# A change to a kernel

A Trainium2 kernel in raw Bass. Each change is traced through the code before it is run; then its result is given, and at the end why.

## The inputs

From the reference program:

~~~python
kernel_name = 'mk_flamingo_gated_d1_seqx_r4_7ec5dc'
~~~

The reference program's inputs, by name, type and shape:

~~~text
x: float32 [32, 112, 256]
ctx_512: float32 [32, 375, 128]
g_xattn: float32 [1]
g_ffn: float32 [1]
L0_xattn_Wq: float32 [256, 256]
L0_xattn_bq: float32 [256]
L0_xattn_Wk: float32 [128, 256]
L0_xattn_bk: float32 [256]
L0_xattn_Wv: float32 [128, 256]
L0_xattn_bv: float32 [256]
L0_xattn_Wo: float32 [256, 256]
L0_xattn_bo: float32 [256]
L0_ffn_Wg: float32 [256, 8]
L0_ffn_W1: float32 [8, 256, 1024]
L0_ffn_b1: float32 [8, 1024]
L0_ffn_W2: float32 [8, 1024, 256]
L0_ffn_b2: float32 [8, 256]
~~~

## The kernel

This version passes the check below. Parts that the changes do not touch are left out, as marked.

~~~python
import concourse.bass as bass
from concourse import mybir
from collections import namedtuple
from contextlib import ExitStack
F32 = mybir.dt.float32
F32R = mybir.dt.float32r
BF16 = mybir.dt.bfloat16
I32 = mybir.dt.int32
ALU = mybir.AluOpType
ACT = mybir.ActivationFunctionType
AXX = mybir.AxisListType.X
B, LQ, D = 32, 112, 256
LK, C = 375, 128
H, DK = 16, 16
NE, FF = 8, 1024
TOK = B * LQ
CAP = TOK * 2 // NE
NG = CAP // 128
EPS = 1e-5
# ... lines 20 to 29 left out
def wait_alone(eng, sem, count, passed):
    wait(eng, sem, count)
    if not isinstance(count, int):
        eng.sem_inc(passed, 1)
class Sems:
    def __init__(self, nc, ctx, stage):
        self.nc, self.ctx, self.stage, self.made = nc, ctx, stage, {}
    def __call__(self, name):
        if name not in self.made:
            self.made[name] = self.ctx.enter_context(self.nc.semaphore(f"{self.stage}_{name}"))
        return self.made[name]
def attention(nc, T, w, x, ctx_in, x1_out, xn_out):
    with ExitStack() as ctx:
        sem = Sems(nc, ctx, "a")
        def sb(name, shape, dt=F32):
            return ctx.enter_context(nc.sbuf_tensor("a_" + name, shape, dt))
        def banks(name, n=2):
            return [ctx.enter_context(nc.psum_tensor(f"a_{name}{i}", [128, 512], F32)) for i in range(n)]
# ... lines 48 to 51 left out
        wo, wg = sb("wo", [128, 2, D]), sb("wg", [128, 2, NE])
# ... lines 53 to 62 left out
        qp = sb("qp", [128, 3, B // 2, 2, 2 * LQ], BF16)
        kp = [sb(f"kp{i}", [128, 3, 2, KPAD], BF16) for i in range(2)]
        kst = [sb(f"kst{i}", [ROWS + 2, H, KPAD], BF16) for i in range(4)]
        V = [sb(f"V{i}", [128, 3, H, VW]) for i in range(2)]
# ... lines 67 to 82 left out
        pT = banks("pT")
        pS = banks("pS")
        pM = banks("pM")
        pO, pK = banks("pO", 1)[0], banks("pK", 1)[0]
# ... lines 87 to 111 left out
        FIRST, LAST, G = -1, B + 2, B // 4
# ... lines 113 to 116 left out
        def live(b):
            return 0 <= b < B
# ... lines 119 to 131 left out
        def x_copies(eng, g):
            for k in range(2):
# ... lines 134 to 136 left out
                else:
                    eng.activation(xnT[:, k, :], pT[k][:, 0:4 * LQ], ACT.Copy).then_inc(xnt_copied, 1)
        block = ctx.enter_context(nc.Block())
        @block.sync
        def _(sp):
# ... lines 142 to 212 left out
            for p in range(2):
                sp.wait_ge(stored[p], B // 2 * 32)
        @block.scalar
        def _(act):
# ... lines 217 to 219 left out
            def q_piece(g, k, t):
                act.wait_ge(q_ready[t], 3 * g + k + 1)
                act.activation(q_part(k, g, t), by_pair(pQ[t]), ACT.Identity, bias=bq[:, t:t + 1])\
# ... lines 223 to 236 left out
            def k_part(b, t, part):
# ... lines 238 to 242 left out
                act.activation(kp[b % 2][:, part, t, 0:LK], k_bank(b, t)[:, 0:LK], ACT.Identity, bias=bk[:, t:t + 1])\
                   .then_inc(k_cut[t], 1)
            def ct_copy(b):
                act.wait_ge(ct_ready, b + 1)
                act.activation(cT[b % 4][:], pM[1][:, 0:LK], ACT.Copy).then_inc(ct_copied, 1)
            def m_copy(b):
                act.wait_ge(mt_ready, b + 1)
                wait(act, mrow_loaded[(b - 1) % 2], 16 * ((b - 1) // 2 + 1))
                act.activation(mT[:], pM[1][0:2 * H, 0:LQ // 2].bitcast(BF16), ACT.Copy).then_inc(mt_copied, 1)
            def values(b, nth):
# ... lines 253 to 255 left out
                for c in ((0, 1) if nth == 0 else (2,)):
                    n = KCH[c][1]
                    src = v_bank(b, nth)[0:n, c % 2 * D:(c % 2 + 1) * D]
                    ins = act.activation(V[b % 2][0:n, c, :, 0:DK], src.rearrange("p (h w) -> p h w", h=H), ACT.Copy)
                ins.then_inc(v_copied, 1)
            root(0)
            act.wait_ge(bq_loaded, 16)
            act.activation(bq[:], bq_raw[:], ACT.Copy, scale=float(DK) ** -0.5).then_inc(bq_ready, 1)
            root(1)
            act.wait_ge(bq_ready, 1)
            for j in range(G):
# ... lines 267 to 275 left out
                if kb is not None:
# ... lines 277 to 281 left out
                if kb is not None:
# ... lines 283 to 291 left out
                if kb is not None:
# ... lines 293 to 297 left out
            for m in range(FIRST, LAST):
                for u in range(12):
                    if live(m + 1):
                        scores(m + 1, u)
                    if u == 0 and live(m):
                        act.wait_ge(o_ready, m + 1)
                        act.activation(O[:], pO[:, 0:4 * LQ], ACT.Copy).then_inc(o_copied, 1)
                    if u == 0 and live(m + 5):
                        k_part(m + 5, 0, 0)
                    if u == 0 and live(m - 2):
                        act.wait_ge(lg_ready, m - 1)
                        act.activation(T.lg[:, (m - 2) * NE:(m - 1) * NE], pM[0][0:LQ, 0:NE], ACT.Copy).then_inc(lg_copied, 1)
# ... lines 310 to 317 left out
                    if u == 5 and live(m):
                        act.wait_ge(cct_ready, m + 1)
                        act.activation(ccT[:], pM[0][:, 0:2 * LQ], ACT.Copy).then_inc(cct_copied, 1)
# ... lines 321 to 324 left out
                    if u == 8 and live(m - 1):
                        act.wait_ge(xt_ready, m)
                        act.activation(x2T[:], pM[0][:, 0:2 * LQ], ACT.Copy).then_inc(xt_copied, 1)
# ... lines 328 to 333 left out
        def _(dve):
            XS = 12
            def x_statistics(g):
# ... lines 337 to 344 left out
                dve.tensor_scalar(xve[p][:], xmv[p][:, :, 1], EPS, None, ALU.add).then_inc(var_ready, 1)
            def x_scale(g):
# ... lines 347 to 350 left out
                dve.tensor_tensor(xrs[p][:], xy0[:], xy0[:], ALU.mult).then_inc(xs, 1)
                dve.wait_ge(xs, XS * g + 10)
                dve.scalar_tensor_tensor(xrs[p][:], xrs[p][:], -0.5, xve[p][:], ALU.mult, ALU.mult).then_inc(xs, 1)
                dve.wait_ge(xs, XS * g + 11)
                dve.scalar_tensor_tensor(xrs[p][:], xrs[p][:], 1.5, xy0[:], ALU.add, ALU.mult).then_inc(xs, 1)
                dve.wait_ge(xs, XS * g + 12)
                if g > 0:
                    dve.sem_inc(rs_ready, 1)
            def x_norm(g, b):
                dve.tensor_scalar(xin[g % 4][:, b, :], xin[g % 4][:, b, :], xmv[g % 2][:, b, 0:1], xrs[g % 2][:, b:b + 1],
                                  ALU.subtract, ALU.mult).then_inc(xn_dve, 1)
            def q_low(g, t):
                dve.wait_ge(q_ready[t], 3 * g + 3)
                dve.tensor_scalar(q_part(2, g, t), by_pair(pQ[t]), bq[:, t:t + 1], None, ALU.add).then_inc(q_cut[t], 1)
# ... lines 365 to 369 left out
            def max_parts(b):
# ... lines 371 to 374 left out
                dve.tensor_tensor(mm[:, 1, :], nm[:], mm[:, 0, :], ALU.subtract).then_inc(m_split, 1)
# ... lines 376 to 379 left out
            def normalise(b):
                src = by_head
                dve.wait_ge(rd_ready, b + 1)
                dve.tensor_tensor(cc[b % 2][:].rearrange("p (k j w) -> p k j w", k=4, j=4), src[:, :, :, 0:DK],
                                  rd[:].unsqueeze(3).to_broadcast([LQ, 4, 4, DK]), ALU.mult).then_inc(ot_used, 1)
            def residual(b):
# ... lines 386 to 391 left out
                dve.tensor_tensor(xo[:], pM[0][0:LQ, 0:D], bo[:], ALU.add).then_inc(wo_read, 1)
                dve.wait_ge(wo_read, b + 1)
                dve.wait_ge(xb_loaded[p], 16 * (b // 2 + 1))
                dve.scalar_tensor_tensor(xo[:], xo[:], gx[0:LQ], xb[p][:], ALU.mult, ALU.add).then_inc(x1_ready, 1)
                dve.wait_ge(x1_ready, b + 1)
                dve.bn_stats(stats[:], xo[:]).then_inc(ln, 1)
            def layernorm(b, k):
                p, yb = b % 2, y[:].bitcast(I32)
                dve.wait_ge(ln, 14 * b + k + 1)
                if k == 0:
                    ins = dve.bn_aggr(mv[:], stats[:])
                elif k == 1:
                    ins = dve.tensor_scalar(var[:], mv[:, 1:2], EPS, None, ALU.add)
                elif k == 2:
                    ins = dve.tensor_scalar(yb, var[:].bitcast(I32), 1, None, ALU.logical_shift_right)
                elif k == 3:
                    ins = dve.tensor_scalar(yb, yb, -1.0, float(0x5f3759df), ALU.mult, ALU.add)
                elif k == 13:
                    ins = dve.tensor_scalar(x2[p][:], x1[p][:], mv[:, 0:1], y[:], ALU.subtract, ALU.mult)
                elif k % 3 == 1:
                    ins = dve.tensor_tensor(yy[:], y[:], y[:], ALU.mult)
                elif k % 3 == 2:
                    ins = dve.scalar_tensor_tensor(yy[:], yy[:], -0.5, var[:], ALU.mult, ALU.mult)
                else:
                    ins = dve.scalar_tensor_tensor(y[:], yy[:], 1.5, y[:], ALU.add, ALU.mult)
                ins.then_inc(x2_ready if k == 13 else ln, 1)
            x_statistics(0)
            dve.wait_ge(wq_loaded, 16)
            for k in range(2):
                dve.tensor_scalar(wq[:, k].rearrange("p t (d h) -> p t d h", h=8),
                                  wq_raw[:, k].rearrange("p (h t d) -> p t d h", h=8, t=2),
                                  float(DK) ** -0.5, None, ALU.mult).then_inc(wq_ready, 1)
# ... lines 424 to 429 left out
            for j in range(G):
# ... lines 431 to 438 left out
                if j == 0:
# ... lines 440 to 443 left out
                    dve.tensor_copy(bv_wide[:], bv_raw[:].unsqueeze(2).to_broadcast([128, 2, LQ])).then_inc(bv_ready, 1)
# ... lines 445 to 456 left out
                if j == 0:
                    dve.wait_ge(bo_ready, 1)
                    dve.tensor_tensor(bo[:], pK[0:LQ, 0:D], bo[:], ALU.add).then_inc(bo_done, 1)
# ... lines 460 to 495 left out
        def _(pool):
            def x_norm(g):
                p = g % 2
                pool.wait_ge(rs_ready, g)
                for b in range(3):
                    pool.tensor_scalar(xin[g % 4][:, b, :], xin[g % 4][:, b, :], xmv[p][:, b, 0:1], xrs[p][:, b:b + 1],
                                       ALU.subtract, ALU.mult).then_inc(xn_ready, 1)
            def ones(i, g):
                pool.wait_ge(xn_ready, 3 * g)
                pool.memset(kst[i][ROWS:ROWS + 2].bitcast(I32), 0x3F803F80).then_inc(ones_set, 1)
# ... lines 506 to 510 left out
            for t, one in marks:
                pool.affine_select(out=t[:], in_=t[:], compare_op=ALU.not_equal, fill=one, base=0,
# ... lines 513 to 515 left out
            for g in range(1, G):
                x_norm(g)
                if g >= 4:
                    ones(g - 4, g)
# ... lines 520 to 524 left out
        def _(pe):
# ... lines 526 to 548 left out
            def bank_free(m, pieces, u):
                at = [p[0] for p in pieces].index(u)
                for back in range(1, 6 * len(pieces)):
                    steps, k = divmod(at - back, len(pieces))
                    _, sem_, off, per, nth = pieces[k]
                    if live(m + steps + off):
                        pe.wait_ge(sem_, per * (m + steps + off) + nth)
# ... lines 556 to 602 left out
            def ct_transposes(b):
                pe.wait_ge(ctx_loaded[b % 2], 32 * (b // 2 + 1))
                for c, (k0, n) in enumerate(KCH):
# ... lines 606 to 622 left out
            for j in range(G):
# ... lines 624 to 635 left out
                if kb is not None:
# ... lines 637 to 647 left out
                if kb is not None:
# ... lines 649 to 659 left out
                if kb is not None:
# ... lines 661 to 676 left out
                if kb is not None:
# ... lines 678 to 680 left out
            for m in range(FIRST, LAST):
# ... lines 682 to 688 left out
                for u in range(12):
# ... lines 690 to 693 left out
                    if u == 1 and live(m - 2):
# ... lines 695 to 698 left out
                        for k in range(2):
                            last = pe.matmul(pM[0][0:LQ, 0:NE], x2T[:, k * LQ:(k + 1) * LQ], wg[:, k, :], start=(k == 0),
# ... lines 701 to 757 left out
                    if u == 9 and live(m + 6):
                        bank_free(m, B_PIECES, 9)
                        ct_transposes(m + 6)
                    if u == 9:
                        maxima_of(m + 3, 5)
                    if u == 9 and live(m):
                        bank_free(m, A_PIECES, 9)
                        pe.wait_ge(cct_copied, m + 1)
                        for k in range(2):
                            last = pe.matmul(pM[0][0:LQ, 0:D], ccT[:, k * LQ:(k + 1) * LQ], wo[:, k, :], start=(k == 0),
                                             stop=(k == 1))
                        last.then_inc(wo_ready, 1)
                    if u == 10:
                        maxima_of(m + 3, 7)
                    if u == 11 and live(m + 1):
                        for quad in range(1, 4):
                            weighted(m + 1, quad)
class Tiles:
    pass
Weights = namedtuple("Weights", "Wq bq Wk bk Wv bv Wo bo Wg g_xattn g_ffn")
def feed_forward_tiles(nc, T, ctx):
    def sb(name, shape, dt=F32):
        return ctx.enter_context(nc.sbuf_tensor(name, shape, dt))
    T.w1, T.w2 = sb("w1", [128, 2, FF]), sb("w2", [128, 8, D])
    T.w1h, T.w1l = ([sb(f"w1{p}{i}", [128, 2, FF], F32R) for i in range(2)] for p in "hl")
    T.w2hl = [sb(f"w2hl{i}", [128, 8, 2, D], F32R) for i in range(2)]
    T.w2h, T.w2l = ([w[:, :, q] for w in T.w2hl] for q in range(2))
    T.parts, T.place = sb("parts", [LQ, NE, 3, B], BF16), sb("place", [LQ, NE, 2, B])
    T.parts_e, T.place_e = sb("parts_e", [LQ, 3, B], BF16), sb("place_e", [LQ, 2, B])
    T.iota_b, T.iota_g, T.iota_p = sb("iota_b", [LQ, B]), sb("iota_g", [LQ, NG]), sb("iota_p", [LQ, 1])
    T.iota_l = sb("iota_l", [LQ, 128])
    T.hot, T.A = sb("hot", [LQ, B, NG], BF16), sb("A", [LQ, B, 5, NG], BF16)
    T.L = [sb(f"L{i}", [LQ, B // 4, 128], BF16) for i in range(4)]
    T.rt = sb("rt", [128, 5, NG])
    T.idx, T.gate = sb("idx", [128, NG], I32), sb("gate", [128, NG])
    sem = Sems(nc, ctx, "f")
# ... lines 794 to 799 stand in the diff
        ins.then_inc(T.listing, 1)
        dve.wait_ge(T.listing, at(LISTING, k))
    wait(dve, T.l_used, at(4, 0))
    dve.tensor_copy(T.parts_e[:].rearrange("p c b -> p (c b)"),
# ... lines 804 to 809 stand in the diff
       .then_inc(T.listing, 1)
# ... lines 811 to 824 stand in the diff
        k = j * (B // 4) + b
        last = pe.matmul(pR[:, 0:5 * NG], T.L[j][:, b, :], T.A[:, k].rearrange("p c g -> p (c g)"),
                         start=(k == 0), stop=(k == B - 1))
    last.then_inc(T.l_used, 1)
def list_end(dve, T, at, pR):
    def link(k, ins):
        ins.then_inc(T.listing, 1)
        dve.wait_ge(T.listing, at(LISTING, k))
    dve.wait_ge(T.l_used, at(4, 4))
    link(7, dve.tensor_copy(T.rt[:].rearrange("p c g -> p (c g)"), pR[:, 0:5 * NG]))
    wait(dve, T.idx_ready, at(2, 0))
    link(8, dve.scalar_tensor_tensor(T.idx[:], T.rt[:, 0, :], float(LQ), T.rt[:, 4, :], ALU.mult, ALU.add))
    link(9, dve.tensor_tensor(T.gate[:], T.rt[:, 1, :], T.rt[:, 2, :], ALU.add))
    link(10, dve.tensor_tensor(T.gate[:], T.gate[:], T.rt[:, 3, :], ALU.add))
    dve.tensor_scalar(T.gate[:], T.gate[:], T.gf[:], None, ALU.mult).then_inc(T.listing, 1)
def weights_high(act, T, p, at):
    act.wait_ge(T.w_loaded, at(32, 32))
    for k in range(4):
        src, h = ((T.w1, T.w1h[p]) if k < 2 else (T.w2, T.w2h[p]))
        part = (slice(None), k) if k < 2 else (slice(None), slice(4 * (k - 2), 4 * (k - 1)))
        act.activation(h[part], src[part], ACT.Copy).then_inc(T.w_high, 1)
def weights_low(eng, T, p, at, k):
    src, h, l = ((T.w1, T.w1h[p], T.w1l[p]) if k < 2 else (T.w2, T.w2h[p], T.w2l[p]))
    part = (slice(None), k) if k < 2 else (slice(None), slice(4 * (k - 2), 4 * (k - 1)))
    eng.wait_ge(T.w_high, at(4, k + 1))
    eng.tensor_tensor(l[part], src[part], h[part].bitcast(F32), ALU.subtract).then_inc(T.w_low, 1)
def load_weights(sp, T, W1, W2, rows1, rows2):
    sp.dma_start(T.w1[:], W1.rearrange("e p f -> (e p) f")[rows1].rearrange("(k p) f -> p k f", k=2))\
      .then_inc(T.w_loaded, 16)
    sp.dma_start(T.w2[:], W2.rearrange("e f d -> (e f) d")[rows2].rearrange("(k p) d -> p k d", k=8))\
# ... lines 855 to 861 stand in the diff
            return ctx.enter_context(nc.sbuf_tensor("r_" + name, shape, dt))
        def banks(name, n=2):
            return [ctx.enter_context(nc.psum_tensor(f"r_{name}{i}", [128, 512], F32)) for i in range(n)]
        en = sb("en", [LQ, EB])
        S = sb("S", [LQ, EB])
# ... lines 867 to 884 stand in the diff
                   [1.5, 2.0, 3.0], [0.125, 0.25, 0.375]]
        ROUNDS = 4 + 11
        def at(per, add):
            return add
        @block.sync
        def _(sp):
            load_weights(sp, T, W1, W2, slice(0, D), slice(0, FF))
            sp.wait_ge(T.w_loaded, 32)
        @block.gpsimd
        def _(pool):
            def then(ins):
                ins.then_inc(consts, 1)
                then.n += 1
                pool.wait_ge(consts, then.n)
            then.n = 0
            for k, row_of in enumerate(FACTORS):
                for j, f in enumerate(row_of):
                    pool.memset(factors[:, k, j:j + 1], f).then_inc(factors_set, 1)
            then(pool.iota(T.iota_b[:], pattern=[[1, B]], base=0, channel_multiplier=0, allow_small_or_imprecise_dtypes=True))
            then(pool.iota(T.iota_g[:], pattern=[[1, NG]], base=0, channel_multiplier=0, allow_small_or_imprecise_dtypes=True))
            then(pool.iota(T.iota_p[:], pattern=[[0, 1]], base=0, channel_multiplier=1, allow_small_or_imprecise_dtypes=True))
            then(pool.iota(T.iota_l[:], pattern=[[1, 128]], base=0, channel_multiplier=0, allow_small_or_imprecise_dtypes=True))
            then(pool.memset(ones[:], 1.0))
            then(pool.memset(same[:], 1.0))
            Q = B // 2
            blocks = same[:].rearrange("p (e q) -> p e q", q=Q)
            then(pool.affine_select(out=blocks, in_=blocks, compare_op=ALU.is_ge, fill=0.0, base=0,
                                    pattern=[[-Q, NE], [0, Q]], channel_multiplier=1))
            then(pool.affine_select(out=blocks, in_=blocks, compare_op=ALU.is_ge, fill=0.0, base=Q - 1,
# ... lines 914 to 919 stand in the diff
        def _(act):
# ... lines 921 to 927 stand in the diff
            for h in range(2):
                last = pe.transpose(pT[:, h * LQ:(h + 1) * LQ], Sr[:, h * 128:(h + 1) * 128], T.ident[0:LQ, 0:LQ])
            last.then_inc(pe_done, 1)
            pe.wait_ge(consts, 9)
# ... lines 932 to 945 stand in the diff
            for h in range(2):
# ... lines 947 to 953 stand in the diff
            def link(ins):
                n[0] += 1
                ins.then_inc(v, 1)
                dve.wait_ge(v, n[0])
            link(dve.tensor_scalar(en[:].rearrange("p (e b) -> p e b", e=NE), T.lg[:].rearrange("p (b e) -> p e b", e=NE),
                                   -87.0, None, ALU.max))
            dve.wait_ge(act_done, 1)
            link(dve.tensor_scalar(en[:], en[:], 1.0, None, ALU.add))
# ... lines 962 to 979 stand in the diff
                                            accum_out=cnt[:, j:j + 1])
                ins.then_inc(counted, 1)
            def best(k, at, r):
                dve.wait_ge(summed, k + 1)
                dve.scalar_tensor_tensor(held[r][:, 0:3], pC[:, 0:3], float(CAP), tries[:], ALU.is_ge, ALU.mult)\
                   .then_inc(v, 1)
                dve.wait_ge(v, at + 1)
                dve.tensor_reduce(held[1 - r][:, 3:4], held[r][:], mybir.AxisListType.X, ALU.max).then_inc(v, 1)
                dve.wait_ge(v, at + 2)
            for k in range(4):
                counts()
                best(k, n[0], k % 2)
# ... lines 992 to 1041 stand in the diff
        sem = Sems(nc, ctx, "e")
        def sb(name, shape, dt=F32):
            return ctx.enter_context(nc.sbuf_tensor("e_" + name, shape, dt))
        def banks(name, n=2):
            return [ctx.enter_context(nc.psum_tensor(f"e_{name}{i}", [128, 512], F32)) for i in range(n)]
        b1raw, b1s = sb("b1raw", [64, 128]), sb("b1s", [128, 64])
        b1s_of = [sb(f"b1e{i}", [128, 8]) for i in range(2)]
        b2s = [sb(f"b2s{i}", [128, D]) for i in range(2)]
        idx, gate = [sb(f"idx{i}", [128, NG], I32) for i in range(2)], [sb(f"gate{i}", [128, NG]) for i in range(2)]
        ex = sb("ex", [128, NG, D])
        exh, exl = sb("exh", [128, 2, CAP], F32R), sb("exl", [128, 2, CAP], F32R)
        hid = [sb(f"hid{i}", [128, 512]) for i in range(4)]
        hh, hl = sb("hh", [128, 8, CAP], F32R), sb("hl", [128, 8, CAP], F32R)
        y = [sb(f"y{i}", [128, D]) for i in range(NG)]
        p1, p2, pT, pR = banks("p1", 3), banks("p2"), banks("pT"), banks("pR", 1)[0]
        b1_loaded, b1_t, b1_c, b1_e = sem("b1_loaded"), sem("b1_t"), sem("b1_c"), sem("b1_e")
        b2_loaded = [sem("b2_loaded0"), sem("b2_loaded1")]
        gathered, added = [sem("gathered0"), sem("gathered1")], sem("added")
        xt_ready, xh_done, xl_done = sem("xt_ready"), sem("xh_done"), sem("xl_done")
        h_ready, hh_done, hl_done = sem("h_ready"), sem("hh_done"), sem("hl_done")
        y_ready, y_half, y_read, y_done, passed = sem("y_ready"), sem("y_half"), sem("y_read"), sem("y_done"), sem("passed")
        block = ctx.enter_context(nc.Block())
        def run(eng, step):
            def static(s):
                step(s // 2, s % 2, lambda off: 0 <= s + off < NE)
            static(-1)
            static(0)
            with eng.Fori(0, (NE - 4) // 2) as i:
                for r in (1, 2):
                    step(i, r, lambda off: True)
            for s in range(NE - 3, NE):
                static(s)
        def count(i, r, off, per, add):
            return i * (2 * per) + ((r + off) * per + add)
        def of(i, r, off):
            return lambda per, add: count(i, r, off, per, add)
        def fills(i, r, off, per, add=0):
            return i * per + ((r + off) // 2 * per + add)
# ... lines 1080 to 1096 left out
        def _(pool):
            def step(i, r, live):
                if live(1):
# ... lines 1100 to 1102 left out
                    wait_alone(pool, T.listing, count(i, r, 1, LISTING, LISTING), passed)
# ... lines 1104 to 1111 left out
                if live(0):
                    wait_alone(pool, added, count(i, r, -1, 16 * NG, 16 * NG), passed)
                    for g in range(NG):
                        wait_alone(pool, y_done, count(i, r, 0, NG, g + 1), passed)
                        pool.indirect_dma_start(out=out, out_offset=bass.IndirectOffsetOnAxis(ap=idx[r % 2][:, g:g + 1], axis=0),
                                                in_=y[g][:], in_offset=None, compute_op=ALU.add).then_inc(added, 16)
            run(pool, step)
            pool.wait_ge(added, NE * NG * 16)
        @block.scalar
        def _(act):
            act.wait_ge(b1_t, 1)
            act.activation(b1s[:], pT[0][:, 0:64], ACT.Copy).then_inc(b1_c, 1)
            act.wait_ge(b1_c, 1)
            def step(i, r, live):
                if live(0):
                    b1e = b1s_of[r % 2]
                    act.activation(b1e[:], b1s[:, bass.ds(count(i, r, 0, 8, 0), 8)], ACT.Copy).then_inc(b1_e, 1)
                    act.wait_ge(b1_e, count(i, r, 0, 1, 1))
                    for c, (g0, g1) in enumerate(CHUNK):
                        n = (g1 - g0) * 128
                        for f in range(8):
# ... lines 1133 to 1135 left out
                            act.activation(hid[k % 4][:, 0:n], p1[k % 3][:, 0:n], ACT.Gelu, bias=b1e[:, f:f + 1])
                            act.activation(hh[:, f, g0 * 128:g1 * 128], p1[k % 3][:, 0:n], ACT.Gelu, bias=b1e[:, f:f + 1])\
                               .then_inc(hh_done, 1)
                def scaled(g):
                    act.wait_ge(y_read, count(i, r, 0, NG, g + 1))
                    act.activation(y[g][:], y[g][:], ACT.Copy, scale=gate[r % 2][:, g:g + 1]).then_inc(y_done, 1)
                def tokens_high(c):
                    g0, g1 = CHUNK[c]
                    for kk in range(2):
                        act.wait_ge(xt_ready, count(i, r, 1, 4, 2 * c + kk + 1))
                        act.activation(exh[:, kk, g0 * 128:g1 * 128], pT[kk][:, 0:(g1 - g0) * 128], ACT.Copy)\
# ... lines 1147 to 1164 left out
        def _(dve):
            def step(i, r, live):
                new = of(i, r, 2)
                first = isinstance(i, int) and i == 0 and r == 0
                near = of(i, r, 1)
                def at(per):
                    return count(i, r, 2, per, 0)
                if live(0):
                    for c, (g0, g1) in enumerate(CHUNK):
                        n = (g1 - g0) * 128
                        for f in range(8):
                            k, cols = 8 * c + f, slice(g0 * 128, g1 * 128)
                            dve.wait_ge(hh_done, count(i, r, 0, 16, k + 1))
                            dve.tensor_tensor(hl[:, f, cols], hid[k % 4][:, 0:n], hh[:, f, cols].bitcast(F32),
                                              ALU.subtract).then_inc(hl_done, 1)
                            if first:
                                if k in (1, 3, 5, 7):
                                    list_rows(dve, T, near, (k - 1) // 2)
                                if k == 12:
                                    list_end(dve, T, near, pR)
                            else:
                                if live(2) and k == 1:
                                    list_start(dve, T, new, at)
                                if live(2) and k in (4, 7, 10, 13):
                                    list_rows(dve, T, new, (k - 4) // 3)
                    dve.wait_ge(b2_loaded[r % 2], fills(i, r, 0, 16, 16))
                def result(g):
                    dve.wait_ge(y_ready, count(i, r, 0, NG, g + 1))
                    wait(dve, added, count(i, r, -1, 16 * NG, 16 * NG))
                    dve.tensor_tensor(y[g][:], p2[g % 2][:, 0:D], b2s[r % 2][:], ALU.add).then_inc(y_half, 1)
                    dve.wait_ge(y_half, count(i, r, 0, NG, g + 1))
                    dve.tensor_tensor(y[g][:], p2[g % 2][:, D:2 * D], y[g][:], ALU.add).then_inc(y_read, 1)
                def tokens_low(c):
                    g0, g1 = CHUNK[c]
                    for kk in range(2):
                        dve.wait_ge(xh_done, count(i, r, 1, 4, 2 * c + kk + 1))
                        dve.tensor_tensor(exl[:, kk, g0 * 128:g1 * 128], pT[kk][:, 0:(g1 - g0) * 128],
                                          exh[:, kk, g0 * 128:g1 * 128].bitcast(F32), ALU.subtract).then_inc(xl_done, 1)
                if live(0):
                    for g in range(4):
                        result(g)
                        if live(1):
                            weights_low(dve, T, (r + 1) % 2, of(i, r, 1), g)
                        if live(2) and g == 2 and not first:
                            list_end(dve, T, new, pR)
                        if g == 2 and first:
                            list_start(dve, T, new, at)
# ... lines 1212 to 1217 stand in the diff
                if live(0):
                    result(4)
                if first:
                    list_rows(dve, T, new, 1)
                if live(1):
                    tokens_low(1)
                if first:
                    list_rows(dve, T, new, 2)
                if live(0):
                    result(5)
                if first:
                    list_rows(dve, T, new, 3)
                if live(0):
                    result(6)
                if first:
                    list_end(dve, T, new, pR)
            run(dve, step)
        @block.tensor
        def _(pe):
            pe.wait_ge(b1_loaded, 16)
            pe.transpose(pT[0][:, 0:64], b1raw[:], T.ident[0:64, 0:64]).then_inc(b1_t, 1)
            pe.wait_ge(b1_c, 1)
            def step(i, r, live):
                first = isinstance(i, int) and i == 0 and r == 0
                if live(0):
                    wh, wl = T.w1h[r % 2], T.w1l[r % 2]
                    pe.wait_ge(T.w_low, count(i, r, 0, 4, 4))
                    for c, (g0, g1) in enumerate(CHUNK):
                        n, cols = (g1 - g0) * 128, slice(g0 * 128, g1 * 128)
                        pe.wait_ge(xl_done, count(i, r, 0, 4, 2 * c + 2))
                        for f in range(8):
                            if 8 * c + f >= 3:
                                pe.wait_ge(hh_done, count(i, r, 0, 16, 8 * c + f - 2))
                            fs, j = slice(f * 128, (f + 1) * 128), 0
                            for k in range(2):
                                for w, v in ((wh, exh), (wh, exl), (wl, exh)):
                                    last = pe.matmul(p1[(8 * c + f) % 3][:, 0:n], w[:, k, fs], v[:, k, cols], start=(j == 0), stop=(j == 5))
                                    j += 1
                            last.then_inc(h_ready, 1)
                            if first and 8 * c + f == 10:
                                for j in range(4):
                                    list_products(pe, T, of(i, r, 1), pR, j)
                def second(g0, g1):
# ... lines 1261 to 1272 left out
                if live(0):
                    second(0, 2)
                if live(0) and live(2) and not first:
                    for j in range(4):
                        list_products(pe, T, new, pR, j)
                if live(0):
                    second(2, 4)
# ... lines 1280 to 1289 left out
                if live(0):
                    second(4, 5)
# ... lines 1292 to 1294 left out
                if live(0):
                    second(5, NG)
                if first:
                    for j in range(4):
                        list_products(pe, T, new, pR, j)
            run(pe, step)
def flamingo_gated_layer(nc, x, ctx_512, g_xattn, g_ffn, Wq, bq, Wk, bk, Wv, bv, Wo, bo, Wg, W1, b1, W2, b2, out):
    T = Tiles()
    x, out = x.rearrange("b p d -> (b p) d"), out.rearrange("b p d -> (b p) d")
    xn = nc.dram_tensor("xn_scratch", [TOK, D], F32, kind="Internal").ap()
    with ExitStack() as ctx:
        T.lg = ctx.enter_context(nc.sbuf_tensor("lg", [LQ, B * NE], F32))
        T.ident = ctx.enter_context(nc.sbuf_tensor("ident", [128, 128], F32))
        T.identb = ctx.enter_context(nc.sbuf_tensor("identb", [128, 128], BF16))
        T.gf = ctx.enter_context(nc.sbuf_tensor("gf", [128, 1], F32))
# ... lines 1310 to 1316 left out
_OUTS = [((B, LQ, D), 'float32')]
def kernel(**inputs):
# ... lines 1319 to 1328 left out
    for i, (shape, dtype) in enumerate(_OUTS):
# ... lines 1330 to 1335 left out
~~~

## The check

Each version is built for the chip and then run in the instruction-level simulator with its race detector on. The run must end, and the outputs must be finite and agree with the reference within bounds. A version can fail by a data race, a semaphore race, a deadlock, NaN or inf, wrong values, a read of memory that it has not written, or a refusal by the build. The simulator fills memory that was never written with NaN and refuses most reads of bytes that still belong to an earlier tile. The race detector takes semaphore waits and drains, with what follows from them, as order. Queue order serves between TensorE's matmuls and transposes, except in the row-tile case below; on another engine it does not order a compute instruction's write after an earlier compute instruction's read, whatever the distance. It also counts as data races, when nothing orders them, two engines on one PSUM bank and 32-partition quadrant, reads included; two matmuls from different row tiles of one tiling mode into one bank and quadrant; and two Pool instructions in which different Q7 cores both read or both write the same 16 partitions, the cores being counted from each operand's start partition. A wait on an engine's compute instruction covers its earlier compute instructions. Most reads of SBUF or PSUM bytes last written under another tensor's name are refused, padding included.

## Change 1, to the kernel above

~~~diff
--- before.py
+++ after.py
@@ -794,6 +794,8 @@
     T.w_loaded, T.w_high, T.w_low = sem("w_loaded"), sem("w_high"), sem("w_low")
     T.listing, T.l_ready, T.l_used, T.idx_ready = sem("listing"), sem("l_ready"), sem("l_used"), sem("idx_ready")
     T.passed = sem("passed")
+    T.spot, T.spot_i = sb("spot", [LQ, NE * B]), [sb(f"spot_i{i}", [LQ, NE * B], I32) for i in range(3)]
+    T.spot_set, T.spots = sem("spot_set"), sem("spots")
 LISTING = 11
 def list_start(dve, T, at, expert):
     def link(k, ins):
@@ -804,6 +806,11 @@
                     T.parts[:].rearrange("p e c b -> p (e c b)")[:, bass.ds(expert(3 * B), 3 * B)]).then_inc(T.listing, 1)
     link(2, dve.tensor_copy(T.place_e[:].rearrange("p c b -> p (c b)"),
                             T.place[:].rearrange("p e c b -> p (e c b)")[:, bass.ds(expert(2 * B), 2 * B)]))
+    list_hot(dve, T, at)
+def list_hot(dve, T, at):
+    def link(k, ins):
+        ins.then_inc(T.listing, 1)
+        dve.wait_ge(T.listing, at(LISTING, k))
     link(3, dve.tensor_tensor(T.hot[:], T.place_e[:, 0].unsqueeze(2).to_broadcast([LQ, B, NG]),
                               T.iota_g[:].unsqueeze(1).to_broadcast([LQ, B, NG]), ALU.is_equal))
     dve.tensor_tensor(T.A[:, :, 0, :], T.hot[:], T.iota_b[:].unsqueeze(2).to_broadcast([LQ, B, NG]), ALU.mult)\
@@ -811,14 +818,26 @@
     dve.tensor_tensor(T.A[:, :, 1:4, :].rearrange("p b c g -> p c b g"), T.hot[:].unsqueeze(1).to_broadcast([LQ, 3, B, NG]),
                       T.parts_e[:].unsqueeze(3).to_broadcast([LQ, 3, B, NG]), ALU.mult).then_inc(T.listing, 1)
     dve.tensor_scalar(T.A[:, :, 4, :], T.hot[:], T.iota_p[:], None, ALU.mult).then_inc(T.listing, 1)
+def all_places(dve, T):
+    pi, hi_i, lo_i = T.spot_i
+    dve.wait_ge(T.spot_set, 1)
+    dve.tensor_scalar(pi[:].rearrange("p (c h) -> p h c", h=2), T.spot[:].rearrange("p (h c) -> p h c", h=2), -1.0, -1.0,
+                      ALU.mult, ALU.add).then_inc(T.spots, 1)
+    dve.wait_ge(T.spots, 1)
+    dve.tensor_scalar(hi_i[:], pi[:], 7, None, ALU.logical_shift_right).then_inc(T.spots, 1)
+    dve.tensor_scalar(lo_i[:], pi[:], 127, None, ALU.bitwise_and).then_inc(T.spots, 1)
+    dve.wait_ge(T.spots, 3)
+    for q, whole in enumerate((hi_i, lo_i)):
+        dve.tensor_copy(T.place[:, :, q, :], whole[:].rearrange("p (e b) -> p e b", e=NE)).then_inc(T.spots, 1)
+    dve.wait_ge(T.spots, 5)
 def list_rows(dve, T, at, j):
     n = B // 4
     wait(dve, T.l_used, at(4, j - 3))
     dve.tensor_tensor(T.L[j][:], T.iota_l[:].unsqueeze(1).to_broadcast([LQ, n, 128]),
                       T.place_e[:, 1, j * n:(j + 1) * n].unsqueeze(2).to_broadcast([LQ, n, 128]), ALU.is_equal)\
        .then_inc(T.l_ready, 1)
-def list_products(pe, T, at, pR, j):
-    pe.wait_ge(T.l_ready, at(4, j + 1))
+def list_products(pe, T, at, pR, j, made=None):
+    pe.wait_ge(T.l_ready, at(4, j + 1 if made is None else made))
     if j == 0:
         pe.wait_ge(T.listing, at(LISTING, 6))
     for b in range(B // 4):
@@ -855,7 +874,6 @@
       .then_inc(T.w_loaded, 16)
 def routing(nc, T, W1, W2):
     EB = NE * B
-    BIG = 4096.0
     with ExitStack() as ctx:
         sem = Sems(nc, ctx, "r")
         def sb(name, shape, dt=F32):
@@ -867,18 +885,24 @@
         Sr = sb("Sr", [LQ, EB])
         ST = sb("ST", [128, 2 * LQ])
         junk = sb("junk", [128, 3, 2 * LQ], BF16)
-        tries, gap = sb("tries", [128, 3]), sb("gap", [128, 3])
+        tries = sb("tries", [128, 3])
         held = [sb(f"held{i}", [128, 4]) for i in range(2)]
         power = sb("power", [128, 1])
+        passing, low = [sb(f"passing{i}", [128, 1]) for i in range(2)], [sb(f"low{i}", [128, 1]) for i in range(2)]
+        hits = sb("hits", [128, 3], BF16)
         factors = sb("factors", [128, 5, 3])
         cnt, ceq, row = sb("cnt", [128, 3], BF16), sb("ceq", [128, 1], BF16), sb("row", [128, 1], BF16)
-        need, off = sb("need", [128, 1]), sb("off", [128, 1])
-        gt, eq, cum, sel, ones = (sb(n, [128, 2 * LQ]) for n in ("gt", "eq", "cum", "sel", "ones"))
+        quota = sb("quota", [128, 1])
+        gt, eq, eqs, gts, cum, sel, ones = (sb(n, [128, 2 * LQ]) for n in ("gt", "eq", "eqs", "gts", "cum", "sel", "ones"))
+        apart = sb("apart", [LQ, B // 4, 128])
         same, below = sb("same", [128, 128], BF16), sb("below", [128, 128], BF16)
-        pi, hi_i, lo_i = (sb(n, [LQ, EB], I32) for n in ("pi", "hi_i", "lo_i"))
+        pi, hi_i, lo_i = (sb(n, [LQ, B], I32) for n in ("pi", "hi_i", "lo_i"))
+        pF = banks("pF", 1)[0]
+        gaps, base = [pF[:, 16 + 4 * i:19 + 4 * i] for i in range(3)], sb("base", [128, 3])
         pT, pC, pP, pR = banks("pT", 1)[0], banks("pC", 1)[0], banks("pP", 1)[0], banks("pR", 1)[0]
         v, pe_done, act_done, consts = sem("v"), sem("pe_done"), sem("act_done"), sem("consts")
-        factors_set = sem("factors_set")
+        factors_set, factors_in = sem("factors_set"), sem("factors_in")
+        parts_set, far, last_rows = sem("parts_set"), sem("far"), sem("last_rows")
         counted, summed = sem("counted"), sem("summed")
         block = ctx.enter_context(nc.Block())
         FACTORS = [[2.0 ** 32, 2.0 ** 64, 2.0 ** 96], [2.0 ** 8, 2.0 ** 16, 2.0 ** 24], [4.0, 16.0, 64.0],
@@ -914,6 +938,18 @@
                                     pattern=[[Q, NE], [0, Q]], channel_multiplier=-1))
             then(pool.affine_select(out=below[:], in_=same[:], compare_op=ALU.is_ge, fill=0.0, base=-1,
                                     pattern=[[1, 128]], channel_multiplier=-1))
+            first, second, third = (T.parts[:, :, k, :] for k in range(3))
+            s_of = S[:].rearrange("p (e b) -> p e b", e=NE)
+            pool.wait_ge(v, 4)
+            pool.tensor_copy(first, s_of).then_inc(parts_set, 1)
+            pool.wait_ge(parts_set, 1)
+            pool.tensor_tensor(s_of, s_of, first, ALU.subtract).then_inc(parts_set, 1)
+            pool.wait_ge(parts_set, 2)
+            pool.tensor_copy(second, s_of).then_inc(parts_set, 1)
+            pool.wait_ge(parts_set, 3)
+            pool.tensor_tensor(third, s_of, second, ALU.subtract).then_inc(parts_set, 1)
+            pool.wait_ge(parts_set, 4)
+            pool.tensor_copy(T.parts_e[:], T.parts[:, 0]).then_inc(T.listing, 1)
             for k in range(4):
                 weights_low(pool, T, 0, at, k)
         @block.scalar
@@ -921,7 +957,17 @@
             act.wait_ge(v, 1)
             act.activation(en[:].rearrange("p (e b) -> p e b", e=NE), en[:].rearrange("p (e b) -> p e b", e=NE), ACT.Exp, scale=-1.0)\
                .then_inc(act_done, 1)
+            act.wait_ge(factors_set, 15)
+            act.activation(pF[:, 0:15], factors[:].rearrange("p a b -> p (a b)"), ACT.Copy).then_inc(factors_in, 1)
             weights_high(act, T, 0, at)
+            act.wait_ge(T.listing, 2)
+            n = B // 4
+            for b in range(n):
+                ins = act.activation(apart[:, b], T.iota_l[:], ACT.Abs, scale=-1.0, bias=T.place_e[:, 1, 3 * n + b:3 * n + b + 1])
+            ins.then_inc(far, 1)
+            act.wait_ge(far, 1)
+            act.activation(T.L[3][:], apart[:], ACT.Relu, scale=-1.0, bias=ones[0:LQ, 0:1]).then_inc(last_rows, 1)
+            act.activation(T.spot[:], pP[0:LQ, 0:EB], ACT.Copy).then_inc(T.spot_set, 1)
         @block.tensor
         def _(pe):
             pe.wait_ge(v, 4)
@@ -932,14 +978,11 @@
             def total(k):
                 pe.wait_ge(counted, k)
                 pe.matmul(pC[:, 0:3], same[:], cnt[:], start=True, stop=True).then_inc(summed, 1)
-            for k in range(5):
+            for k in range(ROUNDS):
                 total(k + 1)
-            with pe.Fori(0, (ROUNDS - 5) // 2) as i:
-                for r in range(2):
-                    total(i * 2 + 6 + r)
             pe.wait_ge(counted, ROUNDS + 1)
-            pe.matmul(pC[:, 0:1], same[:], cnt[:, 0:1], start=True, stop=True)
-            pe.matmul(pC[:, 1:2], below[:], ceq[:], start=True, stop=True).then_inc(summed, 1)
+            pe.matmul(pC[:, 0:1], same[:], cnt[:, 0:1], start=True, stop=False)
+            pe.matmul(pC[:, 0:1], below[:], ceq[:], start=False, stop=True).then_inc(summed, 1)
             pe.wait_ge(counted, ROUNDS + 2)
             pe.matmul(pC[:, 2:3], below[:], row[:], start=True, stop=True).then_inc(summed, 1)
             pe.wait_ge(counted, ROUNDS + 3)
@@ -947,7 +990,9 @@
                 last = pe.transpose(pP[0:LQ, h * 128:(h + 1) * 128], sel[:, h * LQ:(h + 1) * LQ], T.ident[:])
             last.then_inc(summed, 1)
             for j in range(4):
-                list_products(pe, T, at, pR, j)
+                if j == 3:
+                    pe.wait_ge(last_rows, 1)
+                list_products(pe, T, at, pR, j, made=min(j + 1, 3))
         @block.vector
         def _(dve):
             n = [0]
@@ -962,18 +1007,11 @@
             link(dve.reciprocal(S[:], en[:]))
             link(dve.tensor_scalar(Sr[:].rearrange("p (h c) -> p h c", h=2), S[:].rearrange("p (c h) -> p h c", h=2),
                                    2.0 ** 64, 2.0 ** -62, ALU.mult, ALU.max))
-            def by_expert(ap):
-                return ap.rearrange("p (e b) -> p e b", e=NE)
-            first, second, third = (T.parts[:, :, k, :] for k in range(3))
-            link(dve.tensor_copy(first, by_expert(S[:])))
-            link(dve.tensor_tensor(by_expert(S[:]), by_expert(S[:]), first, ALU.subtract))
-            link(dve.tensor_copy(second, by_expert(S[:])))
-            link(dve.tensor_tensor(third, by_expert(S[:]), second, ALU.subtract))
             dve.wait_ge(pe_done, 1)
             link(dve.tensor_copy(ST[:], pT[:, 0:2 * LQ]))
             link(dve.memset(held[0][:, 3:4], 2.0 ** -62))
-            dve.wait_ge(factors_set, 15)
-            link(dve.tensor_scalar(tries[:], factors[:, 0, :], held[0][:, 3:4], None, ALU.mult))
+            dve.wait_ge(factors_in, 1)
+            link(dve.tensor_scalar(tries[:], pF[:, 0:3], held[0][:, 3:4], None, ALU.mult))
             def counts():
                 for j in range(3):
                     ins = dve.tensor_scalar(junk[:, j], ST[:], tries[:, j:j + 1], None, ALU.is_ge, ALU.add,
@@ -992,50 +1030,63 @@
                 n[0] += 2
                 now = held[1 - k % 2][:, 3:4]
                 if k < 3:
-                    link(dve.tensor_scalar(tries[:], factors[:, k + 1, :], now, None, ALU.mult))
+                    link(dve.tensor_scalar(tries[:], pF[:, 3 * k + 3:3 * k + 6], now, None, ALU.mult))
             link(dve.tensor_scalar(power[:].bitcast(I32), now.bitcast(I32), 0x7F800000, None, ALU.bitwise_and))
-            link(dve.tensor_scalar(gap[:], factors[:, 4, :], power[:], None, ALU.mult))
-            link(dve.tensor_scalar(tries[:], gap[:], now, None, ALU.add))
-            base = n[0]
-            def fraction(k, at, r):
+            link(dve.tensor_scalar(gaps[0], pF[:, 12:15], power[:], None, ALU.mult))
+            link(dve.tensor_scalar(tries[:], gaps[0], now, None, ALU.add))
+            def step_of(r):
+                return gaps[r % 3][:, 0:1]
+            def raised(r, old):
+                return dve.scalar_tensor_tensor(low[r % 2][:], step_of(r), passing[r % 2][:], old, ALU.mult, ALU.add)
+            for r in range(ROUNDS - 4):
                 counts()
-                dve.tensor_scalar(gap[:], gap[:], 0.25, None, ALU.mult).then_inc(v, 1)
-                best(k, at + 1, r)
-                dve.tensor_scalar(tries[:], gap[:], held[1 - r][:, 3:4], None, ALU.add).then_inc(v, 1)
-                dve.wait_ge(v, at + 4)
-            fraction(4, base, 0)
-            with dve.Fori(0, (ROUNDS - 5) // 2) as i:
-                for r in range(2):
-                    fraction(i * 2 + 5 + r, i * 8 + (base + 4 + 4 * r), 1 - r)
-            n[0] = base + 4 * (ROUNDS - 4)
-            cand = held[1][:, 3:4]
+                if r > 0:
+                    n[0] += 1
+                    raised(r - 1, now).then_inc(v, 1)
+                    now = low[(r - 1) % 2][:]
+                if r < ROUNDS - 5:
+                    link(dve.tensor_scalar(gaps[(r + 1) % 3], gaps[r % 3], 0.25, None, ALU.mult))
+                    link(dve.tensor_scalar(base[:], gaps[(r + 1) % 3], now, None, ALU.add))
+                dve.wait_ge(v, n[0])
+                dve.wait_ge(summed, r + 5)
+                link(dve.tensor_scalar(hits[:], pC[:, 0:3], float(CAP), None, ALU.is_ge, ALU.add, accum_out=passing[r % 2][:]))
+                if r < ROUNDS - 5:
+                    link(dve.scalar_tensor_tensor(tries[:], step_of(r).to_broadcast([128, 3]), passing[r % 2][:], base[:], ALU.mult,
+                                                  ALU.add))
+            link(raised(ROUNDS - 5, now))
+            cand = low[(ROUNDS - 5) % 2][:]
             dve.tensor_scalar(gt[:], ST[:], cand, None, ALU.is_gt, ALU.add, accum_out=cnt[:, 0:1])
             dve.tensor_scalar(eq[:], ST[:], cand, None, ALU.is_equal, ALU.add, accum_out=ceq[:]).then_inc(counted, 1)
             dve.wait_ge(counted, ROUNDS + 1)
-            link(dve.tensor_tensor_scan(cum[:], ones[:], eq[:], 0.0, ALU.mult, ALU.add))
+            n[0] += 3
+            dve.tensor_tensor_scan(eqs[:], ones[:], eq[:], 0.0, ALU.mult, ALU.subtract).then_inc(v, 1)
             dve.wait_ge(summed, ROUNDS + 1)
-            link(dve.tensor_scalar(need[:], pC[:, 0:1], -1.0, float(CAP), ALU.mult, ALU.add))
-            link(dve.tensor_copy(off[:], pC[:, 1:2]))
-            link(dve.tensor_scalar(cum[:], cum[:], off[:], need[:], ALU.add, ALU.is_le))
-            link(dve.tensor_tensor(cum[:], cum[:], eq[:], ALU.mult))
-            link(dve.tensor_tensor(sel[:], cum[:], gt[:], ALU.add))
-            link(dve.tensor_tensor_scan(cum[:], ones[:], sel[:], 0.0, ALU.mult, ALU.add))
+            dve.tensor_scalar(quota[:], pC[:, 0:1], float(CAP), 0.0, ALU.subtract, ALU.min).then_inc(v, 1)
+            dve.tensor_tensor_scan(gts[:], ones[:], gt[:], 0.0, ALU.mult, ALU.add).then_inc(v, 1)
+            dve.wait_ge(v, n[0])
+            link(dve.scalar_tensor_tensor(cum[:], eqs[:], quota[:], gts[:], ALU.max, ALU.subtract))
             dve.tensor_copy(row[:], cum[:, 2 * LQ - 1:2 * LQ]).then_inc(counted, 1)
+            link(dve.scalar_tensor_tensor(eq[:], eqs[:], quota[:], eq[:], ALU.is_ge, ALU.mult))
+            link(dve.tensor_tensor(sel[:], eq[:], gt[:], ALU.add))
             dve.wait_ge(summed, ROUNDS + 2)
-            link(dve.tensor_scalar(off[:], pC[:, 2:3], -(BIG + 1.0), None, ALU.add))
-            link(dve.scalar_tensor_tensor(sel[:], cum[:], off[:], sel[:], ALU.add, ALU.mult))
-            dve.tensor_scalar(sel[:], sel[:], BIG, None, ALU.add).then_inc(counted, 1)
+            link(dve.tensor_copy(quota[:], pC[:, 2:3]))
+            dve.scalar_tensor_tensor(sel[:], cum[:], quota[:], sel[:], ALU.add, ALU.mult).then_inc(counted, 1)
             dve.wait_ge(summed, ROUNDS + 3)
-            link(dve.tensor_copy(pi[:].rearrange("p (c h) -> p h c", h=2), pP[0:LQ, 0:EB].rearrange("p (h c) -> p h c", h=2)))
-            link(dve.tensor_scalar(hi_i[:], pi[:], 7, None, ALU.logical_shift_right))
-            link(dve.tensor_scalar(lo_i[:], pi[:], 127, None, ALU.bitwise_and))
-            link(dve.tensor_copy(T.place[:, :, 0, :], by_expert(hi_i[:])))
-            link(dve.tensor_copy(T.place[:, :, 1, :], by_expert(lo_i[:])))
+            link(dve.tensor_scalar(pi[:].rearrange("p (c h) -> p h c", h=2),
+                                   pP[0:LQ, 0:EB].rearrange("p (h c) -> p h c", h=2)[:, :, 0:B // 2], -1.0, -1.0, ALU.mult, ALU.add))
+            dve.tensor_scalar(hi_i[:], pi[:], 7, None, ALU.logical_shift_right).then_inc(v, 1)
+            dve.tensor_scalar(lo_i[:], pi[:], 127, None, ALU.bitwise_and).then_inc(v, 1)
+            n[0] += 2
+            dve.wait_ge(v, n[0])
+            dve.tensor_copy(T.place_e[:, 0], hi_i[:])
+            dve.tensor_copy(T.place_e[:, 1], lo_i[:]).then_inc(T.listing, 1)
+            dve.wait_ge(T.listing, 2)
             dve.wait_ge(consts, 9)
-            list_start(dve, T, at, lambda per: 0)
-            for j in range(4):
+            list_hot(dve, T, at)
+            for j in range(3):
                 list_rows(dve, T, at, j)
             list_end(dve, T, at, pR)
+            dve.sem_inc(T.l_ready, 1)
 def experts(nc, T, xn, W1, b1, W2, b2, out):
     CHUNK = [(0, 4), (4, NG)]
     with ExitStack() as ctx:
@@ -1212,6 +1263,7 @@
                 if live(1):
                     tokens_low(0)
                 if not live(0):
+                    all_places(dve, T)
                     list_start(dve, T, new, at)
                 if first:
                     list_rows(dve, T, new, 0)
~~~

### Trace

1. The diff in order, alterations only.
- `feed_forward_tiles`: new `T.spot` [LQ, 256] F32, three `T.spot_i` I32, semaphores `spot_set`, `spots`.
- `list_start` is split; its tail becomes `list_hot` (`T.hot`, `T.A`, listing counts 3 to 6).
- New `all_places` (spot to `T.place`); `list_products` gains `made`.
- `routing` tiles: `passing`, `low`, `hits`, `quota`, `eqs`, `gts`, `apart`, `base`, a PSUM bank `pF` with three `gaps`; `pi`, `hi_i`, `lo_i` shrink to [LQ, B].
- Pool: splits `S` into `T.parts` and writes `T.parts_e`, incrementing `T.listing`.
- ACT: copies factors into `pF`, builds `T.L[3]`, copies `pP` to `T.spot`.
- PE: unrolled totals, a two-matmul group in `pC[:, 0:1]`, a wait on `last_rows`.
- DVE: new threshold search, new selection, expert 0 only for the places, three `list_rows`, a final `sem_inc`.
- `experts`: `all_places` before the first `list_start`.

2. Space. The shared tiles grow by 4 KiB. NG = 7, CAP = 896. Weights take about 80 KiB and the other shared tiles about 19.5 KiB with the spots; the expert tiles take about 95 KiB (`hh` and `hl` 56, `exh` and `exl` 14, `hid` 8, `ex` 7, `y` 7, the rest small). The sum near 197 KiB is under the roughly 208 usable, by more than 5 KiB. Routing's PSUM goes from four banks to five of eight.

3. Does the Pool block read `S` finished, and does anything still need the old `S`? `pool.wait_ge(v, 4)`: the links are max, add 1, reciprocal, `Sr`, so 4 covers both the writing of `S` and its read into `Sr`. The DVE lines that used `S` afterwards are removed. Each Pool step waits for the previous one on `parts_set` 1 to 4. All operands are SBUF and start at partition 0, so each core stays on its own partitions. Nothing is found.

4. `T.listing` now has two incrementers. Pool adds 1 after `parts_e`, DVE adds 1 after `place_e[:, 1]`. Can a wait at 2 be met otherwise? The next DVE increment, `link(3, ...)`, stands after `dve.wait_ge(T.listing, 2)`, so the value 2 needs exactly one from each. No wait at 1 remains in routing. Then 3, 4, 5, 6 in `list_hot`, 7 to 10 and 11 in `list_end`: the constant 11 holds for later experts.

5. ACT's part. `act.wait_ge(factors_set, 15)` covers the fifteen memsets, then `pF[:, 0:15]` is written and DVE waits on `factors_in`. ACT never touches `pF` again, so no two engines meet in that bank. The Abs instructions read `T.iota_l` and `place_e[:, 1, 24..31]`, the Relu reads `ones`. ACT never waits on `consts`: who orders those? Listing 2 includes Pool's increment, which comes after every `then(...)`, and a wait on an engine's compute instruction covers its earlier compute instructions. `far` orders `apart`.

6. Value of `L[3]`: relu(1 − |place − iota|) on integers is 1 at equality and otherwise 0, as `is_equal` gives. `place_e` is F32, so the bias is legal. PE runs j = 0, 1, 2 at `l_ready` 1, 2, 3, and j = 3 at `last_rows` 1 and `l_ready` 3. `list_end` waits for `l_used` 4, then `sem_inc` brings `l_ready` to 4, the base that expert 1's `at(4, j + 1)` expects. Is that `sem_inc` a false completion signal? The three row writes were already consumed through `l_used`, so it carries no data.

7. Deadlock. ACT's first activation feeds DVE, Pool's memsets feed ACT, SP's loads feed `weights_high`, and DVE's listing feeds ACT's tail. After `factors_in`, DVE blocks on ACT again only in `list_end`, through PE and `last_rows`, and ACT needs only listing 2 by then. No cycle.

8. The `pP` bank: PE transposes, `summed` 18, DVE reads into `pi` and waits on `v`, then listing 2, then ACT reads. PE does not write `pP` again, and `pR` is another bank. Ordered on both sides.

9. Search, r = 0: `counts` makes `counted` 5; `gaps[1]` = 0.25·`gaps[0]`, `base` = `gaps[1]` + now; wait for `summed` 5; `passing[0]` counts tries reaching CAP; tries = step·passing + base. r = 1: `raised(0)` writes `low[0]` and is counted in `n`; `gaps[2]` and `base` follow under waits. Middle, r = 5: `raised(4)` reads `gaps[1]`, then `gaps[0]` is overwritten; its last reader, `raised(3)` in r = 4, was covered by that round's waits. Last, r = 10: `raised(9)` writes `low[1]`, `dve.wait_ge(v, n[0])` covers it, then `summed` 15 = ROUNDS. `raised(10)` uses `gaps[1]`, `passing[0]`, and `cand` is `low[0]`. `tries` are multiples of step, so the number passing times the step is the best one. The step ends at 0.125·4^-10 = 2^-23 of the power, so every sum stays exact.

10. PSUM operands there: where `step_of(r)` is read, it is the only PSUM tensor input of the instruction; `base`, `old` and `passing` are SBUF. The Trainium skill's PSUM page allows at most one PSUM tensor input on VectorE and wants 4-byte writes; `gaps` are fp32.

11. Does PE overwrite `pC` while DVE reads it? PE waits for `counted`; each increment follows a `tries` link that follows the linked read of `pC`. The pair in `pC[:, 0:1]` runs with start then accumulate; it waits for `counted` 16, after `hits`. `pC[:, 2:3]` waits for 17, incremented by the `row` copy, after `dve.wait_ge(v, n[0])` has covered `quota`. The fresh start clears bits only, as the Trainium skill's PSUM page has it, and `pC[:, 0:1]` has been read already.

12. Selection values. `eqs` is the negative running tie count. `quota` = min(greater + ties in earlier rows − 896, 0), the negative of the remaining places. `eqs >= quota` keeps the first ones; max(eqs, quota) − gts is the negative running count kept. `row` is at least −224, exact in bf16. sel = −rank for kept tokens, 0 for others; −x − 1 gives rank − 1 or −1. For −1 the shift gives a huge group that matches no `iota_g`, so `hot` is 0 and row 127 is harmless.
`quota` is overwritten after the linked `eq` and `cum` that read it; `row` reads `cum`, which stays.

13. Layout. `pP` columns are h·128 + 16e + q, and `[:, :, 0:B // 2]` takes q = 0..15 of expert 0; written as (c h), b = 2q + h. `all_places` does the same over 128 columns, giving 32e + b. `T.spot` is written whole under its own name before `spot_set` 1. `all_places` runs once, at s = −1, waits up to `spots` 5, and only then does `list_start` read expert 1 of `T.place`. Expert 0 uses `place_e` directly.

14. Weighing. No fault was met. The riskiest new access is ACT's read of `iota_l`, `ones` and `place_e` on one wait; `act.wait_ge(T.listing, 2)`, needing one increment from Pool and one from DVE, closes it. The forecast is that the version passes.

Verdict before the run: it passes the check (chance of passing: 87 in 100).

### Result

The version passed the check. It also gave the right result on a Trainium2 chip.

## Why change 1 passed

A near version failed with a data race:

~~~text
PsumBankConflict: PSUM bank conflict (core 0): Activation READ(r_pP0) and the earlier DVE READ(r_pP0) both use PSUM bank 3, partitions 0-31, and nothing orders them: the earlier instruction is DVE instruction #1462 and engine Activation is only synchronized with DVE instructions through #1461.
[cut]
~~~

From that version to this one:

~~~diff
--- before.py
+++ after.py
@@ -837,6 +837,6 @@
                       T.place_e[:, 1, j * n:(j + 1) * n].unsqueeze(2).to_broadcast([LQ, n, 128]), ALU.is_equal)\
        .then_inc(T.l_ready, 1)
-def list_products(pe, T, at, pR, j):
-    pe.wait_ge(T.l_ready, at(4, j + 1))
+def list_products(pe, T, at, pR, j, made=None):
+    pe.wait_ge(T.l_ready, at(4, j + 1 if made is None else made))
     if j == 0:
         pe.wait_ge(T.listing, at(LISTING, 6))
@@ -961,6 +961,4 @@
             act.activation(pF[:, 0:15], factors[:].rearrange("p a b -> p (a b)"), ACT.Copy).then_inc(factors_in, 1)
             weights_high(act, T, 0, at)
-            act.wait_ge(summed, ROUNDS + 3)
-            act.activation(T.spot[:], pP[0:LQ, 0:EB], ACT.Copy).then_inc(T.spot_set, 1)
             act.wait_ge(T.listing, 2)
             n = B // 4
@@ -970,4 +968,5 @@
             act.wait_ge(far, 1)
             act.activation(T.L[3][:], apart[:], ACT.Relu, scale=-1.0, bias=ones[0:LQ, 0:1]).then_inc(last_rows, 1)
+            act.activation(T.spot[:], pP[0:LQ, 0:EB], ACT.Copy).then_inc(T.spot_set, 1)
         @block.tensor
         def _(pe):
@@ -994,5 +993,5 @@
                 if j == 3:
                     pe.wait_ge(last_rows, 1)
-                list_products(pe, T, at, pR, j)
+                list_products(pe, T, at, pR, j, made=min(j + 1, 3))
         @block.vector
         def _(dve):
@@ -1087,6 +1086,6 @@
             for j in range(3):
                 list_rows(dve, T, at, j)
+            list_end(dve, T, at, pR)
             dve.sem_inc(T.l_ready, 1)
-            list_end(dve, T, at, pR)
 def experts(nc, T, xn, W1, b1, W2, b2, out):
     CHUNK = [(0, 4), (4, NG)]
~~~

The easiest place to break was the bank `pP`, which two engines now read: DVE for expert 0 in `pi`, and ACT for `T.spot`. The message and the Trainium skill's PSUM page state the rule: two engines on one bank and quadrant need an order, reads included.

In the near version ACT copied `pP` right after `act.wait_ge(summed, ROUNDS + 3)`. DVE starts its own `pP` read on the same count, 18, so nothing ordered the two reads. The message names Activation READ against DVE READ of `r_pP0`; DVE instruction #1462 is likely the `pi` line.

Here the copy stands last on ACT, behind `act.wait_ge(T.listing, 2)`. Pool gives `T.listing` one increment and DVE the other. DVE's stands on the `place_e[:, 1]` copy, issued after `link` has waited for the `pi` read. Two therefore means that DVE's read has ended, and PE writes `pP` no more.

The near version also had `dve.sem_inc(T.l_ready, 1)` ahead of `list_end`, with PE waiting for 4. The `made` argument and the later increment likely close a separate hole there, where the bare increment could count before the row writes landed. Not run: the printed message shows only the bank conflict.

The trace in hindsight. The forecast was right. Step 8 decided it: it follows `pP` from `summed` 18 through DVE's `pi` read and listing 2 to ACT's copy, the order that the near version lacked. Step 4 supports it, since the value 2 needs one increment from each engine. Step 14 ranks the `iota_l`, `ones` and `place_e` reads as riskiest, though the same wait guards the `pP` read. Step 6 rightly ties `l_ready` 3 and `last_rows` to the row writes and the late `sem_inc` to `l_used` 4. Recounted: 11 search rounds, a last step of 2^-23, `cand` in `low[0]`, `T.listing` reaching 11. The pass settles the value doubts of steps 9, 12 and 13 for the tested inputs.

To carry over. When a change gives a PSUM bank a second reading engine, check that a wait orders that read after the first engine's read has finished, and not only after the matmul or transpose that filled the bank.
